# A change to a kernel

A Trainium2 kernel in raw Bass. Each change is traced through the code before it is run; then its result is given, and at the end why.

## The inputs

The reference program's inputs, by name, type and shape:

~~~text
L0_attn_hidden_states: float32 [8, 512, 128]
L0_attn_W_in: float32 [128, 256]
L0_attn_W_xproj: float32 [128, 40]
L0_attn_W_dt: float32 [8, 128]
L0_attn_b_dt: float32 [128]
L0_attn_A_log: float32 [128, 16]
L0_attn_D: float32 [128]
L0_attn_W_out: float32 [256, 128]
L0_attn_K_x: float32 [128, 1, 4]
L0_attn_b_x: float32 [128]
L0_attn_K_z: float32 [128, 1, 4]
L0_attn_b_z: float32 [128]
L0_ffn_router_w: float32 [16, 128]
L0_ffn_bias: float32 [16]
L0_ffn_gate_w: float32 [16, 128, 128]
L0_ffn_up_w: float32 [16, 128, 128]
L0_ffn_down_w: float32 [16, 128, 128]
L0_ffn_sh_gate_w: float32 [128, 256]
L0_ffn_sh_up_w: float32 [128, 256]
L0_ffn_sh_down_w: float32 [256, 128]
~~~

## The kernel

This version passes the check below. Parts that the changes do not touch are left out, as marked.

~~~python
import numpy as np
import concourse.bass as bass
from concourse import mybir
from contextlib import ExitStack
FP32 = mybir.dt.float32
F32R = mybir.dt.float32r
BF16 = mybir.dt.bfloat16
ALU = mybir.AluOpType
ACT = mybir.ActivationFunctionType
AX = mybir.AxisListType
P = 128
D = 128
BATCH, SEQ = 8, 512
TT = SEQ // P
E, NSH = 16, 2
NE = E + NSH
GROUPS, TOP_EXPERTS, TOP_GROUPS = 4, 4, 2
EPG = E // GROUPS
ROUTE_SCALE = 2.5
# ... lines 20 to 25 stand in the diff
         (-1.4247416849819245, 2.7021171047885773), (-2.3216944609803276, 0.4324090385033215))
LOG1P_SCALE = 0.00523258431847857
LN_STEPS = 2 * TT + 1
def run(pieces):
    for _ in pieces:
        pass
class Steps:
    def __init__(self, eng, sem, base):
        self.eng, self.sem, self.base, self.n = eng, sem, base, 0
    def do(self, ins):
        ins.then_inc(self.sem, 1)
        self.n += 1
    def settle(self):
        self.eng.wait_ge(self.sem, self.base + self.n)
    def settle_apart(self):
        self.settle()
        self.eng.sem_inc(self.sem, 1)
        self.n += 1
def program(nc, x_in, w_in, w_xproj, w_dt, b_dt, a_log, d_skip, w_out, k_x, b_x, k_z, b_z,
            router_w, route_bias, gate_w, up_w, down_w, sh_gate_w, sh_up_w, sh_down_w, out):
    ctx = ExitStack()
    with ctx:
        def sb(name, shape, dt=FP32):
            return ctx.enter_context(nc.sbuf_tensor(name, shape, dt))
        def sem(name):
# ... lines 51 to 57 stand in the diff
        xn = sb("xn", [P, TT, D])
        stats = sb("stats", [P, TT, 6])
        mean_var = sb("mean_var", [P, TT, 2])
        var_eps = sb("var_eps", [P, TT])
        rstd = sb("rstd", [P, TT])
        minus_half = sb("minus_half", [P, TT])
# ... lines 64 to 72 stand in the diff
        sg = sb("sg", [P, 2, SEQ])
        act = sb("act", [P, 2, SEQ])
        act_hi = sb("act_hi", [P, 3, SEQ], F32R)
# ... lines 76 to 82 stand in the diff
        pair_sum = sb("pair_sum", [P, TT * GROUPS, 6])
        g_score = sb("g_score", [P, TT, GROUPS])
        g_ge = sb("g_ge", [P, TT, GROUPS, GROUPS])
        g_gt = sb("g_gt", [P, TT, GROUPS, GROUPS])
        g_rank = sb("g_rank", [P, TT * GROUPS])
        g_in = sb("g_in", [P, TT * GROUPS])
        masked = sb("masked", [P, TT, E])
        top8 = sb("top8", [P, TT, 8])
        above = sb("above", [P, TT, E])
        tied = sb("tied", [P, TT, E])
        n_above = sb("n_above", [P, TT])
        tie_at = sb("tie_at", [P, TT, E])
# ... lines 95 to 101 stand in the diff
        w_xp = sb("w_xp", [P, RANK + 2 * NS])
        w_xp_t = sb("w_xp_t", [RANK, P])
        w_dt_sb = sb("w_dt_sb", [RANK, P])
        w_delta = sb("w_delta", [P, P])
# ... lines 106 to 110 left out
        a_log_sb = sb("a_log_sb", [P, NS])
        a_neg = sb("a_neg", [P, NS])
        log_consts = sb("log_consts", [P, 2 * len(LOG1P)])
        sel_n = sb("sel_n", [P, 2 * NS, P], BF16)
        x_pad = sb("x_pad", [P, SEQ + TAPS - 1])
        u = [sb(f"u{n}", [P, SEQ]) for n in range(2)]
        z = [sb(f"z{n}", [P, SEQ]) for n in range(2)]
        delta = [sb(f"delta{n}", [P, SEQ]) for n in range(2)]
        du = [sb(f"du{n}", [P, SEQ]) for n in range(2)]
        bc_parts = [sb(f"bc_parts{n}", [P, SEQ], BF16) for n in range(2)]
# ... lines 121 to 129 stand in the diff
class Phase:
    def __init__(self, nc, tag, own, **sems):
        self.nc, self.tag, self.own, self.sems = nc, tag, own, sems
        self.programs, self.started, self.buffer = {}, {}, {}
    def buffers(self):
        room = ExitStack()
        for name, shape, dt in self.own:
            self.buffer[name] = room.enter_context(self.nc.sbuf_tensor(f"{self.tag}_{name}", shape, dt))
# ... lines 138 to 163 left out
        @block.tensor
        def _(pe):
            stages("tensor", pe)
# ... lines 167 to 178 stand in the diff
        self.zeroed, self.consts = sem("zeroed"), sem("consts")
        self.selectors_done, self.edges, self.lo_pool = sem("selectors_done"), sem("edges"), sem("lo_pool")
        self.hi_done, self.lo_done, self.taps_done = sem("hi_done"), sem("lo_done"), sem("taps_done")
        self.xp_pe, self.xp_act, self.a_step = sem("xp_pe"), sem("xp_act"), sem("a_step")
    def load(self, sp):
        m = self.m
        x_sb, stage, x_in = m["x_sb"], m["stage"], m["x_in"]
        sp.dma_start(x_sb[:, 1], x_in[0].rearrange("(t p) d -> p t d", p=P)).then_inc(self.x_first, 16)
        sp.dma_start(m["router_sb"][:, :], m["router_w"]).then_inc(self.router_loaded, 16)
        sp.dma_start(m["bias_sb"][:, :, :],
                     m["route_bias"].partition_broadcast(P).unsqueeze(1).broadcast_to([P, TT, E])
                     ).then_inc(self.router_loaded, 16)
        for (a, b), done in zip(self.CHUNKS, self.experts_loaded):
            if a == 0:
                srcs = (m["sh_gate_w"].rearrange("d (q f) -> d q f", q=NSH),
                        m["sh_up_w"].rearrange("d (q f) -> d q f", q=NSH),
                        m["sh_down_w"].rearrange("(q f) d -> f q d", q=NSH))
            else:
# ... lines 197 to 203 stand in the diff
                 (m["taps_row"][:, 1].rearrange("p c k -> p (c k)"), m["k_z"].partition_broadcast(P)),
                 (m["w_xp"][:, :], m["w_xproj"]), (m["w_dt_sb"][:, :], m["w_dt"]),
                 (m["w_out_sb"][:, :, :], m["w_out"].rearrange("(h c) d -> c h d", h=2)),
                 (m["b_x_sb"][:, :], m["b_x"]), (m["b_z_sb"][:, :], m["b_z"]), (m["b_dt_sb"][:, :], m["b_dt"]),
                 (m["d_sb"][:, :], m["d_skip"]), (m["a_log_sb"][:, :], m["a_log"])]
        for dst, src in small:
            sp.dma_start(dst, src).then_inc(self.small_loaded, 16)
        self.small = 16 * len(small)
    def wait_small(self, eng):
# ... lines 213 to 226 stand in the diff
    def pool_zeros(self, pool):
        nc, m = self.nc, self.m
        for v in (m["act_hi"][:].bitcast(FP32), m["act_lo"][:].bitcast(FP32)):
            nc.gpsimd.memset(v, 0.0).then_inc(self.zeroed, 1)
# ... lines 231 to 243 stand in the diff
                  m["bc_parts"][1][:], m["u"][1][:], m["z"][1][:], m["y_sb"][:]):
            nc.gpsimd.memset(v, 0.0).then_inc(self.edges, 1)
        for n in range(self.DVE_CHUNKS, len(self.CHUNKS)):
            self.low_part(nc.gpsimd, pool, n, self.lo_pool)
        self.wait_small(pool)
        for h in range(2):
            for k in range(TAPS):
                nc.gpsimd.tensor_tensor(m["w_tap"][:, h, k, :], m["w_in_sb"][:, h, :], m["taps_row"][:, h, :, k],
                                        ALU.mult).then_inc(self.taps_done, 1)
# ... lines 253 to 258 left out
    def act_selector(self, ae, name, rows):
        m = self.m
        ae.wait_ge(self.selects, self.SELECTS)
        self.nc.scalar.activation(m[name][:], m[f"{name}_row"][:].unsqueeze(2).broadcast_to([P, rows, P]),
                                  ACT.Copy).then_inc(self.selectors_done, 1)
    def low_part(self, engine, queue, n, done):
# ... lines 265 to 267 left out
        engine.tensor_tensor(flat(self.m["w_lo"]), flat(self.m["stage"]),
                             flat(self.m["w_hi"]).bitcast(FP32), ALU.subtract).then_inc(done, 1)
# ... lines 270 to 277 left out
                pe.wait_ge(self.lo_done, n + 1)
            elif k == a:
                pe.wait_ge(self.lo_pool, n + 1 - self.DVE_CHUNKS)
# ... lines 281 to 287 stand in the diff
            if n == len(LOG1P) - 1:
                b *= LOG1P_SCALE
            zero.do(nc.vector.memset(m["log_consts"][:, 2 * n:2 * n + 1], a))
            zero.do(nc.vector.memset(m["log_consts"][:, 2 * n + 1:2 * n + 2], b))
        zero.settle()
        zero.do(nc.vector.memset(m["same_tile"][:, :, 0:1], 0.0))
        zero.settle()
    def pe_delta_weight(self, pe, bank):
        nc, m = self.nc, self.m
        self.wait_small(pe)
        nc.tensor.transpose(bank[0:RANK, 0, 0:P], m["w_xp"][:, 0:RANK], m["ident"][:, :]).then_inc(self.xp_pe, 1)
        pe.wait_ge(self.xp_act, 1)
        nc.tensor.matmul(bank[:, 1, 0:P], m["w_xp_t"][:, :], m["w_dt_sb"][:, :], start=True,
                         stop=True).then_inc(self.xp_pe, 1)
    def act_delta_weight(self, ae, bank):
        nc, m = self.nc, self.m
        ae.wait_ge(self.xp_pe, 1)
        nc.scalar.activation(m["w_xp_t"][:, :], bank[0:RANK, 0, 0:P], ACT.Copy).then_inc(self.xp_act, 1)
        ae.wait_ge(self.xp_pe, 2)
        nc.scalar.activation(m["w_delta"][:, :], bank[:, 1, 0:P], ACT.Copy).then_inc(self.xp_act, 1)
# ... lines 308 to 313 left out
def norm_stats(nc, steps, x_sb, slot, stats, mean_var, var_eps, ready):
    for t in range(TT):
        steps.do(nc.vector.bn_stats(stats[:, t, :], x_sb[:, slot, t, :]))
    yield
    steps.settle_apart()
    for t in range(TT):
        steps.do(nc.vector.bn_aggr(mean_var[:, t, :], stats[:, t, :]))
    steps.settle()
    nc.vector.tensor_scalar(var_eps[:, :], mean_var[:, :, 1], EPS, None, ALU.add).then_inc(ready, 1)
    yield
def norm_apply(nc, x_sb, slot, xn, mean_var, rstd, done):
# ... lines 325 to 347 stand in the diff
    down_done = sem("down_done")
    acc_read, ot_ready, x_added = sem("acc_read"), sem("ot_ready"), sem("x_added")
# ... lines 350 to 388 stand in the diff
                                            ALU.subtract).then_inc(lo_ready, 1)
        yield
    def scalar_program(ae):
        nc.scalar.preload_act_table_set("silu_and_others")
# ... lines 393 to 398 stand in the diff
                                 scale=0.5).then_inc(tanh_ready, 1)
        def read_acc(i):
            nc.scalar.activation(out_t[:, :], acc, ACT.Copy, scale=0.5).then_inc(acc_read, 1)
        copy_xt(0)
        if setup:
# ... lines 404 to 412 stand in the diff
            for q in range(2):
# ... lines 414 to 425 stand in the diff
                        nc.scalar.activation(act_hi[:, j % 3], act[:, j % 2], ACT.Copy).then_inc(hi_ready, 1)
# ... lines 427 to 439 stand in the diff
        read_acc(BATCH)
# ... lines 441 to 453 stand in the diff
        def route(r, first=False):
            s = Steps(dve, route_step, r * ROUTE_STEPS)
            flat = lambda a: a[:].rearrange("p t e -> p (t e)")
            grouped = lambda a: a[:].rearrange("p t (g e) -> p (t g) e", g=GROUPS)
            gs = g_score[:].rearrange("p t g -> p (t g)")
            dve.wait_ge(tanh_ready, r + 1)
            s.do(nc.vector.tensor_scalar(flat(score), flat(th), 0.5, 0.5, ALU.mult, ALU.add))
            s.settle()
            s.do(nc.vector.tensor_tensor(flat(biased), flat(score), flat(bias_sb), ALU.add))
            s.settle()
# ... lines 464 to 514 left out
            s.settle()
            yield
            s.do(nc.vector.tensor_tensor(picked[:], picked[:], above[:], ALU.add))
            s.settle()
            s.do(nc.vector.tensor_tensor(picked[:], picked[:], score[:], ALU.mult))
            s.settle()
            s.do(nc.vector.tensor_reduce(total[:], picked[:], AX.X, ALU.add))
            s.settle()
            yield
            s.do(nc.vector.tensor_scalar(total[:], total[:], 1e-20, None, ALU.add))
# ... lines 525 to 555 stand in the diff
                                    ALU.add).then_inc(x_added, 1)
        if setup:
            dve.wait_ge(setup.x_first, 16)
        run(stats_of(0, 1))
        if before_it:
            dve.wait_ge(before_it.sems["xt_ready"], BATCH + 2)
# ... lines 562 to 612 stand in the diff
    def tensor_program(pe):
        def transpose_xn(r):
            pe.wait_ge(xn_ready, TT * (r + 1))
            for t in range(TT):
                last = nc.tensor.transpose(misc[:, t * P:(t + 1) * P], xn[:, t, :], ident[:, :])
            last.then_inc(xt_ready, 1)
        def logits(r):
            pe.wait_ge(xt_copied, r + 1)
            for t in range(TT):
# ... lines 622 to 632 stand in the diff
            pe.wait_ge(lo_ready, i * NE + k + 1 + LAG)
            if k == 0:
                pe.wait_ge(acc_read, i + 1)
            dt = w_hi[:, j, 2, :], w_lo[:, j, 2, :]
            first, last = j == 0, j == NE - 1
            nc.tensor.matmul(acc, dt[0], act_hi[:, j % 3], start=first, stop=False, skip_group_check=True)
            nc.tensor.matmul(acc, dt[1], act_hi[:, j % 3], start=False, stop=False, skip_group_check=True)
            nc.tensor.matmul(acc, dt[0], act_lo[:, j % 3], start=False, stop=last,
                             skip_group_check=True).then_inc(down_done, 1)
        def transpose_out(i):
            pe.wait_ge(acc_read, i + 1)
            for t in range(TT):
                last = nc.tensor.transpose(misc[:, t * P:(t + 1) * P], out_t[:, t * P:(t + 1) * P], ident[:, :])
            last.then_inc(ot_ready, 1)
        def product(dst, n, k, q, new_row=None):
            if new_row is not None:
                pe.wait_ge(x_split, 2 * new_row + 1)
            nc.tensor.matmul(dst, w_hi[:, k, n, :], x_hi[:, q], start=True, stop=False)
            nc.tensor.matmul(dst, w_lo[:, k, n, :], x_hi[:, q], start=False, stop=False)
            if new_row is not None:
# ... lines 653 to 659 stand in the diff
        if setup:
            pe.wait_ge(setup.router_loaded, 32)
        logits(0)
        yield
        x_hi, x_lo = (phase.buffer[name] for name in ("x_hi", "x_lo"))
# ... lines 665 to 672 stand in the diff
                for k in range(NE):
                    g = i * NE + k
                    if setup:
                        setup.pe_wait_parts(pe, k)
                    pe.wait_ge(sg_ready, g + 1)
                    product(h_bank[:, k % 2], 0, k, q, i if k == 0 else None).then_inc(h_ready, 1)
                    if k < LAG:
# ... lines 680 to 706 stand in the diff
        transpose_out(BATCH)
    phase.programs = dict(sync=sync_program, gpsimd=gpsimd_program, scalar=scalar_program,
                          vector=vector_program, tensor=tensor_program)
    return phase
def mamba_phase(nc, ctx, m, setup, before_it):
    (x_sb, ident, xn, stats, mean_var, var_eps, rstd, minus_half, bank, w_tap, w_xp, w_delta, w_out_sb,
     b_x_sb, b_z_sb, b_dt_sb, d_sb, a_neg, log_consts, sel_n, x_pad, u, z, delta, du, bc_parts, y_sb, stage) = (
        m[n] for n in (
            "x_sb ident xn stats mean_var var_eps rstd minus_half bank w_tap w_xp w_delta w_out_sb b_x_sb "
            "b_z_sb b_dt_sb d_sb a_neg log_consts sel_n x_pad u z delta du bc_parts y_sb stage").split())
    b_bank, c_bank = bank[0], bank[1]
    y_acc, misc = bank[2][:, 0, :], bank[2][:, 1, :]
# ... lines 719 to 733 left out
    rest, second = m["xt"][:, :], m["c_t"][:, :]
    assert at[0] <= NE * 3 * P
    def sem(name):
        return ctx.enter_context(nc.semaphore(f"mb_{name}"))
    var_ready, rstd_ready, xn_ready, norm_step = (
        sem("var_ready"), sem("rstd_ready"), sem("xn_ready"), sem("norm_step"))
    xt_ready, xt_copied, conv_ready, gated = sem("xt_ready"), sem("xt_copied"), sem("conv_ready"), sem("gated")
    bc_ready, dt_ready = sem("bc_ready"), sem("dt_ready")
    first_part, rest_ready, second_part, parts_ready = (
        sem("first_part"), sem("rest_ready"), sem("second_part"), sem("parts_ready"))
# ... lines 744 to 750 left out
    x_added = sem("x_added")
# ... lines 752 to 756 left out
    phase = Phase(nc, "mb", [("states", [P, 2, 2, SEQ], FP32)], gated=gated, xt_ready=xt_ready)
# ... lines 758 to 760 left out
    def gpsimd_program(pool):
        def norm_root(r):
            pool.wait_ge(var_ready, r + 1)
            nc.gpsimd.tensor_tensor(rstd[:, :], var_eps[:, :], minus_half[:, :], ALU.pow).then_inc(rstd_ready, 1)
        def soft(r, q):
# ... lines 766 to 777 left out
            nc.gpsimd.tensor_tensor(du[q][:, :], delta[q][:, :], u[q][:, :], ALU.mult).then_inc(du_ready, 1)
# ... lines 779 to 795 left out
    def scalar_program(ae):
        def copy_xt(r):
            ae.wait_ge(xt_ready, r + 1)
            nc.scalar.activation(x_pad[:, 1:SEQ + 1], misc, ACT.Copy).then_inc(xt_copied, 1)
# ... lines 800 to 803 left out
        def parts(r, q):
            ae.wait_ge(bc_ready, r + 1)
            nc.scalar.activation(bc_parts[q][0:2 * NS, :], front[0:2 * NS, 0, :], ACT.Copy).then_inc(first_part, 1)
            yield
            ae.wait_ge(rest_ready, r + 1)
            nc.scalar.activation(second[0:2 * NS, :], rest[0:2 * NS, :], ACT.Copy).then_inc(second_part, 1)
            yield
            nc.scalar.activation(bc_parts[q][2 * NS:4 * NS, :], rest[0:2 * NS, :], ACT.Copy).then_inc(parts_ready, 1)
# ... lines 812 to 842 left out
        softening, splitting = soft(0), parts(0, 0)
# ... lines 844 to 846 left out
        ae.sem_inc(soft_act, ACT_SOFT - SQUARES)
# ... lines 848 to 852 left out
        with ae.Fori(0, BATCH // 2) as turn:
            for q in range(2):
                i = turn * 2 + q
                for n in range(PAIRS):
# ... lines 857 to 863 left out
                    if n == 2:
                        ae.wait_ge(soft_pool, (i + 1) * POOL_SOFT)
                        softening, splitting = soft(i + 1), parts(i + 1, 1 - q)
# ... lines 867 to 877 left out
    def vector_program(dve):
        def stats_of(r, slot):
            steps = Steps(dve, norm_step, r * LN_STEPS)
            return norm_stats(nc, steps, x_sb, slot, stats, mean_var, var_eps, var_ready)
        def apply_to(r, slot):
            dve.wait_ge(rstd_ready, r + 1)
            norm_apply(nc, x_sb, slot, xn, mean_var, rstd, xn_ready)
        def parts(r, q):
            dve.wait_ge(first_part, r + 1)
            nc.vector.tensor_tensor(rest[0:2 * NS, :], front[0:2 * NS, 0, :], bc_parts[q][0:2 * NS, :],
                                    ALU.subtract).then_inc(rest_ready, 1)
            yield
            dve.wait_ge(second_part, r + 1)
            nc.vector.tensor_tensor(bc_parts[q][4 * NS:6 * NS, :], rest[0:2 * NS, :], second[0:2 * NS, :],
                                    ALU.subtract).then_inc(parts_ready, 1)
            yield
        def first_soft():
# ... lines 895 to 904 left out
            nc.vector.tensor_tensor(du[0][:, :], delta[0][:, :], u[0][:, :], ALU.mult).then_inc(du_ready, 1)
        dve.sem_inc(scan_done, 2)
        dve.sem_inc(mul_done, 2)
        for credited in (sum_done, pair_added, out_ready, x_added):
            dve.sem_inc(credited, 1)
# ... lines 910 to 916 left out
        dve.wait_ge(xt_ready, 1)
        apply_to(1, 2)
        splitting = parts(0, 0)
# ... lines 920 to 922 left out
        def input_of(g, n, q):
            dve.wait_ge(b_ready, g + 1)
            dve.wait_ge(scan_done, g + 1)
            nc.vector.tensor_tensor(state_in[n % 2], du[q][:, :].unsqueeze(1).broadcast_to([P, 2, SEQ]),
                                    b_bank[:], ALU.mult).then_inc(in_done, 1)
        def finish_y(i, q):
            dve.wait_ge(sum_done, i * PAIRS + 2)
            dve.wait_ge(out_ready, i + 1)
            nc.vector.scalar_tensor_tensor(y_sb[:, :], u[q][:, :], d_sb[:, 0:1], y_acc,
                                           ALU.mult, ALU.add).then_inc(y_ready, 1)
        dve.wait_ge(du_ready, 1)
        input_of(0, 0, 0)
        with dve.Fori(0, BATCH // 2) as turn:
            for q in range(2):
                i = turn * 2 + q
                splitting = parts(i + 1, 1 - q)
                for n in range(PAIRS):
# ... lines 940 to 956 left out
                    nc.vector.tensor_tensor(state_c[:, n % 2], states[:, n % 2], c_bank[:],
                                            ALU.mult).then_inc(mul_done, 1)
# ... lines 959 to 962 left out
                    if n == 5:
                        dve.wait_ge(out_ready, i + 2)
                        nc.vector.tensor_tensor(x_sb[:, i], x_sb[:, i],
                                                misc.rearrange("p (t d) -> p t d", t=TT),
                                                ALU.add).then_inc(x_added, 1)
                    if n == 6:
                        dve.wait_ge(xt_ready, i + 2)
# ... lines 970 to 972 left out
        dve.wait_ge(out_ready, BATCH + 2)
        nc.vector.tensor_tensor(x_sb[:, BATCH], x_sb[:, BATCH], misc.rearrange("p (t d) -> p t d", t=TT),
                                ALU.add).then_inc(x_added, 1)
        dve.wait_ge(x_added, BATCH + 2)
    def tensor_program(pe):
        def transpose_xn(r):
            pe.wait_ge(x_added, r)
            pe.wait_ge(xn_ready, TT * (r + 1))
            for t in range(TT):
                last = nc.tensor.transpose(misc[:, t * P:(t + 1) * P], xn[:, t, :], ident[:, :])
            last.then_inc(xt_ready, 1)
        def conv(r, h, taps):
            pe.wait_ge(xt_copied, r + 1)
            for k in taps:
                last = nc.tensor.matmul(front[:, h, :], w_tap[:, h, k, :], x_pad[:, k:k + SEQ],
                                        start=(k == 0), stop=(k == TAPS - 1))
            if TAPS - 1 in taps:
                last.then_inc(conv_ready, 1)
# ... lines 991 to 997 left out
        def spread(dst, i, n, q, c):
            for s in range(2):
                last = nc.tensor.matmul(dst[:, s, :], sel_n[:, c * NS + 2 * n + s, :], bc_parts[q][:, :],
# ... lines 1001 to 1006 left out
        def project_out(i, q, tiles):
            pe.wait_ge(y_ready, i + 1)
            for t in tiles:
                cols = slice(t * P, (t + 1) * P)
                nc.tensor.matmul(misc[:, cols], y_sb[:, cols], w_out_sb[:, 0, :], start=True, stop=False)
                last = nc.tensor.matmul(misc[:, cols], z[1 - q][:, cols], w_out_sb[:, 1, :], start=False,
                                        stop=True)
            if TT - 1 in tiles:
                last.then_inc(out_ready, 1)
# ... lines 1016 to 1022 stand in the diff
        project_bc(0, 0)
        project_delta(0, 0)
        pe.wait_ge(soft_act, 2)
        conv(0, 1, range(TAPS))
        transpose_xn(1)
        pe.wait_ge(parts_ready, 2)
        spread(b_bank, 0, 0, 0, 0).then_inc(b_ready, 1)
        pe.wait_ge(zeroed, 3)
        nc.tensor.matmul(y_acc, ident[:, :], state_c[:, 1, 0, :], start=True, stop=False, skip_group_check=True)
        with pe.Fori(0, BATCH // 2) as turn:
            for q in range(2):
# ... lines 1034 to 1041 left out
                for n in range(PAIRS):
# ... lines 1043 to 1046 left out
                    else:
                        pe.wait_ge(parts_ready, 2 * (i + 2))
                        spread(b_bank, i, 0, 1 - q, 0).then_inc(b_ready, 1)
                    if n == 3:
                        pe.wait_ge(xt_copied, i + 2)
# ... lines 1052 to 1056 left out
                    spread(c_bank, i, n, q, 1).then_inc(c_ready, 1)
# ... lines 1058 to 1064 left out
        pe.wait_ge(xt_copied, BATCH + 2)
        project_out(BATCH, 0, range(TT))
    phase.programs = dict(sync=sync_program, gpsimd=gpsimd_program, scalar=scalar_program,
                          vector=vector_program, tensor=tensor_program)
# ... lines 1069 to 1094 left out
~~~

## The check

Each version is built for the chip and then run in the instruction-level simulator with its race detector on. The run must end, and the outputs must be finite and agree with the reference within bounds. A version can fail by a data race, a semaphore race, a deadlock, NaN or inf, wrong values, a read of memory that it has not written, or a refusal by the build. The simulator fills memory that was never written with NaN and refuses most reads of bytes that still belong to an earlier tile. The race detector takes semaphore waits and drains, with what follows from them, as order. Queue order serves between TensorE's matmuls and transposes, except in the row-tile case below; on another engine it does not order a compute instruction's write after an earlier compute instruction's read, whatever the distance. It also counts as data races, when nothing orders them, two engines on one PSUM bank and 32-partition quadrant, reads included; two matmuls from different row tiles of one tiling mode into one bank and quadrant; and two Pool instructions in which different Q7 cores both read or both write the same 16 partitions, the cores being counted from each operand's start partition. A wait on an engine's compute instruction covers its earlier compute instructions. Most reads of SBUF or PSUM bytes last written under another tensor's name are refused, padding included.

## Change 1, to the kernel above

~~~diff
--- before.py
+++ after.py
@@ -20,6 +20,7 @@
 NS, RANK, TAPS = 16, 8, 4
 EPS = 1e-5
 LAG = 3
+C_SLOTS = 8
 PARTS = 3
 PAIRS = NS // 2
 LOG1P = ((1.009357526868805, 1.1060679102671753), (-0.08225465651132796, 3.2574848537500833),
@@ -51,7 +52,6 @@
             return ctx.enter_context(nc.semaphore(name))
         x_sb = sb("x_sb", [P, BATCH + 3, TT, D])
         ident = sb("ident", [P, P])
-        ident_bf = sb("ident_bf", [P, P], BF16)
         w_hi = sb("w_hi", [P, NE, 3, P], F32R)
         w_lo = sb("w_lo", [P, NE, 3, P], F32R)
         stage = sb("stage", [P, NE, 3, P])
@@ -64,9 +64,7 @@
         bank = [ctx.enter_context(nc.psum_tensor(f"bank{n}", [P, 2, SEQ], FP32)) for n in range(4)]
         router_sb = sb("router_sb", [P, E])
         bias_sb = sb("bias_sb", [P, TT, E])
-        sel_e_row = sb("sel_e_row", [P, E], BF16)
         sel_n_row = sb("sel_n_row", [P, 2 * NS], BF16)
-        sel_e = sb("sel_e", [P, E, P], BF16)
         before = sb("before", [P, GROUPS, GROUPS])
         same_tile = sb("same_tile", [P, TT, E])
         xt = sb("xt", [P, SEQ])
@@ -76,7 +74,9 @@
         act_lo = sb("act_lo", [P, 3, SEQ], F32R)
         out_t = sb("out_t", [P, SEQ])
         c_t = sb("c_t", [P, SEQ], BF16)
-        c_parts = sb("c_parts", [P, TT, P], BF16)
+        c_rows = sb("c_rows", [E, SEQ])
+        c_ring = sb("c_ring", [P, C_SLOTS, SEQ])
+        c_dram = nc.dram_tensor("c_dram", (2, BATCH, E, SEQ), FP32, kind="Internal").ap()
         th = sb("th", [P, TT, E])
         score = sb("score", [P, TT, E])
         biased = sb("biased", [P, TT, E])
@@ -95,7 +95,6 @@
         picked = sb("picked", [P, TT, E])
         total = sb("total", [P, TT])
         comb = sb("comb", [P, TT, E])
-        rest = sb("rest", [P, TT, E])
         w_in_sb = sb("w_in_sb", [P, 2, P])
         taps_row = sb("taps_row", [P, 2, P, TAPS])
         w_tap = sb("w_tap", [P, 2, TAPS, P])
@@ -121,9 +120,9 @@
         y_sb = sb("y_sb", [P, SEQ])
         shared = dict(locals())
         setup = Setup(nc, ctx, shared)
-        f1 = moe_phase(nc, ctx, "f1", shared, setup, None, None)
+        f1 = moe_phase(nc, ctx, "f1", shared, setup, c_dram[0], None, None)
         mamba = mamba_phase(nc, ctx, shared, setup, f1)
-        f2 = moe_phase(nc, ctx, "f2", shared, None, out, mamba)
+        f2 = moe_phase(nc, ctx, "f2", shared, None, c_dram[1], out, mamba)
         for phase, following in ((f1, mamba), (mamba, f2), (f2, None)):
             with phase.buffers():
                 run_block(nc, phase, following)
@@ -167,12 +166,12 @@
 class Setup:
     CHUNKS = [(0, NSH), (NE - LAG, NE), (NSH, 6), (6, 10), (10, NE - LAG)]
     DVE_CHUNKS = 3
-    SELECTS = 2 * (1 + PARTS)
+    SELECTS = 1 + PARTS
     def __init__(self, nc, ctx, m):
         self.nc, self.m = nc, m
         def sem(name):
             return ctx.enter_context(nc.semaphore(name))
-        self.x_first, self.x_rest = sem("x_first"), sem("x_rest")
+        self.x_first, self.x_second, self.x_rest = sem("x_first"), sem("x_second"), sem("x_rest")
         self.router_loaded, self.small_loaded = sem("router_loaded"), sem("small_loaded")
         self.experts_loaded = [sem(f"experts_loaded{n}") for n in range(len(self.CHUNKS))]
         self.idents, self.halves, self.selects = sem("idents"), sem("halves"), sem("selects")
@@ -197,7 +196,9 @@
                 srcs = [m[n][a - NSH:b - NSH].rearrange("e r c -> r e c") for n in ("gate_w", "up_w", "down_w")]
             for n, src in enumerate(srcs):
                 sp.dma_start(stage[:, a:b, n, :], src).then_inc(done, 16)
-        sp.dma_start(x_sb[:, 2:BATCH + 1], x_in[1:BATCH].rearrange("b (t p) d -> p b t d", p=P)
+            if a == 0:
+                sp.dma_start(x_sb[:, 2], x_in[1].rearrange("(t p) d -> p t d", p=P)).then_inc(self.x_second, 16)
+        sp.dma_start(x_sb[:, 3:BATCH + 1], x_in[2:BATCH].rearrange("b (t p) d -> p b t d", p=P)
                      ).then_inc(self.x_rest, 16)
         small = [(m["w_in_sb"][:, :, :], m["w_in"].rearrange("d (h c) -> d h c", h=2)),
                  (m["taps_row"][:, 0].rearrange("p c k -> p (c k)"), m["k_x"].partition_broadcast(P)),
@@ -213,14 +214,12 @@
         eng.wait_ge(self.small_loaded, self.small)
     def pool_first(self, pool):
         nc, m = self.nc, self.m
-        for v in (m["ident"], m["ident_bf"]):
-            nc.gpsimd.memset(v[:], 0.0).then_inc(self.idents, 1)
+        nc.gpsimd.memset(m["ident"][:], 0.0).then_inc(self.idents, 1)
         nc.gpsimd.memset(m["before"][:], 1.0).then_inc(self.idents, 1)
         nc.gpsimd.memset(m["minus_half"][:], -0.5).then_inc(self.halves, 1)
-        pool.wait_ge(self.idents, 3)
-        for v in (m["ident"], m["ident_bf"]):
-            nc.gpsimd.affine_select(out=v[:], in_=v[:], compare_op=ALU.not_equal, fill=1.0, base=0,
-                                    pattern=[[-1, P]], channel_multiplier=1).then_inc(self.idents, 1)
+        pool.wait_ge(self.idents, 2)
+        nc.gpsimd.affine_select(out=m["ident"][:], in_=m["ident"][:], compare_op=ALU.not_equal, fill=1.0, base=0,
+                                pattern=[[-1, P]], channel_multiplier=1).then_inc(self.idents, 1)
         nc.gpsimd.affine_select(out=m["before"][:], in_=m["before"][:], compare_op=ALU.is_gt, fill=0.0, base=0,
                                 pattern=[[1, GROUPS], [-1, GROUPS]], channel_multiplier=0).then_inc(self.idents, 1)
         pool.wait_ge(self.halves, 1)
@@ -231,13 +230,12 @@
     def pool_second(self, pool):
         nc, m = self.nc, self.m
         steps = Steps(pool, self.selects, 0)
-        for v in (m["sel_e_row"], m["sel_n_row"]):
-            steps.do(nc.gpsimd.memset(v[:], 0.0))
+        row = m["sel_n_row"]
+        steps.do(nc.gpsimd.memset(row[:], 0.0))
         for part in range(PARTS):
             steps.settle()
-            for v, rows in ((m["sel_e_row"], E), (m["sel_n_row"], 2 * NS)):
-                steps.do(nc.gpsimd.affine_select(out=v[:], in_=v[:], compare_op=ALU.not_equal, fill=1.0,
-                                                 base=-part * rows, pattern=[[-1, rows]], channel_multiplier=1))
+            steps.do(nc.gpsimd.affine_select(out=row[:], in_=row[:], compare_op=ALU.not_equal, fill=1.0,
+                                             base=-part * 2 * NS, pattern=[[-1, 2 * NS]], channel_multiplier=1))
         steps.settle()
         assert steps.n == self.SELECTS
         for v in (m["x_pad"][:, 0:1], m["x_pad"][:, SEQ + 1:SEQ + TAPS - 1], m["bc_parts"][0][:],
@@ -281,7 +279,7 @@
     def dve_zeros(self, dve):
         nc, m = self.nc, self.m
         zero = Steps(dve, self.consts, 0)
-        for v in (m["x_sb"][:, 0], m["x_sb"][:, BATCH + 1:], m["c_parts"][:]):
+        for v in (m["x_sb"][:, 0], m["x_sb"][:, BATCH + 1:]):
             zero.do(nc.vector.memset(v, 0.0))
         zero.do(nc.vector.memset(m["same_tile"][:], 1.0))
         for n, (a, b) in enumerate(LOG1P):
@@ -325,23 +323,23 @@
     for t in range(TT):
         nc.vector.tensor_scalar(xn[:, t, :], x_sb[:, slot, t, :], mean_var[:, t, 0:1], rstd[:, t:t + 1],
                                 ALU.subtract, ALU.mult).then_inc(done, 1)
-def moe_phase(nc, ctx, tag, m, setup, out, before_it):
-    (x_sb, ident, ident_bf, w_hi, w_lo, xn, stats, mean_var, var_eps, rstd, minus_half, bank, router_sb,
-     bias_sb, sel_e, before, same_tile, xt, sg, act, act_hi, act_lo, out_t, c_t, c_parts, th,
+def moe_phase(nc, ctx, tag, m, setup, c_dram, out, before_it):
+    (x_sb, ident, w_hi, w_lo, xn, stats, mean_var, var_eps, rstd, minus_half, bank, router_sb,
+     bias_sb, before, same_tile, xt, sg, act, act_hi, act_lo, out_t, c_rows, c_ring, th,
      score, biased, pair_sum, g_score, g_ge, g_gt, g_rank, g_in, masked, top8, above, tied, n_above, tie_at,
-     picked, total, comb, rest) = (m[n] for n in (
-         "x_sb ident ident_bf w_hi w_lo xn stats mean_var var_eps rstd minus_half bank router_sb bias_sb "
-         "sel_e before same_tile xt sg act act_hi act_lo out_t c_t c_parts th score biased "
-         "pair_sum g_score g_ge g_gt g_rank g_in masked top8 above tied n_above tie_at picked total comb "
-         "rest").split())
-    h_bank, u_bank, c_bank = (bank[n] for n in range(3))
+     picked, total, comb) = (m[n] for n in (
+         "x_sb ident w_hi w_lo xn stats mean_var var_eps rstd minus_half bank router_sb bias_sb "
+         "before same_tile xt sg act act_hi act_lo out_t c_rows c_ring th score biased "
+         "pair_sum g_score g_ge g_gt g_rank g_in masked top8 above tied n_above tie_at picked total comb"
+         ).split())
+    h_bank, u_bank, s_bank = (bank[n] for n in range(3))
     acc, misc = bank[3][:, 0, :], bank[3][:, 1, :]
-    misc_bf = misc.bitcast(BF16)
     def sem(name):
         return ctx.enter_context(nc.semaphore(f"{tag}_{name}"))
-    h_ready, u_ready, cb_ready = sem("h_ready"), sem("u_ready"), sem("cb_ready")
+    h_ready, u_ready = sem("h_ready"), sem("u_ready")
     sg_ready = sem("sg_ready")
     w_done = sem("w_done")
+    c_loaded = [sem(f"c_loaded{n}") for n in range(C_SLOTS)]
     act_ready = sem("act_ready")
     hi_ready = sem("hi_ready")
     lo_ready = sem("lo_ready")
@@ -350,39 +348,67 @@
     var_ready, rstd_ready, xn_ready = sem("var_ready"), sem("rstd_ready"), sem("xn_ready")
     xt_ready, xt_copied, logits_ready, tanh_ready = (
         sem("xt_ready"), sem("xt_copied"), sem("logits_ready"), sem("tanh_ready"))
-    parts_ready, ct_ready, ct_copied, x_split = (
-        sem("parts_ready"), sem("ct_ready"), sem("ct_copied"), sem("x_split"))
+    comb_ready, ct_ready, ct_copied, ct_stored, x_split = (
+        sem("comb_ready"), sem("ct_ready"), sem("ct_copied"), sem("ct_stored"), sem("x_split"))
     norm_step, route_step, stored = sem("norm_step"), sem("route_step"), sem("stored")
-    ROUTE_STEPS = 34
+    ROUTE_STEPS = 30
     phase = Phase(nc, tag, [("x_hi", [P, 2, SEQ], F32R), ("x_lo", [P, 2, SEQ], F32R)], w_done=w_done)
     def sync_program(sp):
         if setup:
             setup.load(sp)
         yield
+        rows = None if out is None else out.rearrange("b (t p) d -> b p t d", p=P)
+        for i in range(BATCH):
+            sp.wait_ge(ct_copied, i + 1)
+            sp.dma_start(c_dram[i], c_rows[:, :]).then_inc(ct_stored, 16)
+            sp.wait_ge(ct_stored, 16 * (i + 1))
+            for e in range(E):
+                r = i * E + e
+                if r >= C_SLOTS:
+                    sp.wait_ge(w_done, r + 1)
+                sp.dma_start(c_ring[:, e % C_SLOTS, :], c_dram[i, e].partition_broadcast(P)
+                             ).then_inc(c_loaded[e % C_SLOTS], 16)
+                if out is not None and i and e == E - 4:
+                    sp.wait_ge(x_added, i + 1)
+                    sp.dma_start(rows[i - 1], x_sb[:, i]).then_inc(stored, 16)
         if out is not None:
-            rows = out.rearrange("b (t p) d -> b p t d", p=P)
-            with sp.Fori(0, BATCH) as i:
-                sp.wait_ge(x_added, i + 2)
-                sp.dma_start(rows[i], x_sb[:, i + 1]).then_inc(stored, 16)
+            sp.wait_ge(x_added, BATCH + 1)
+            sp.dma_start(rows[BATCH - 1], x_sb[:, BATCH]).then_inc(stored, 16)
             sp.wait_ge(stored, 16 * BATCH)
         yield
     def gpsimd_program(pool):
         def norm_root(r):
             pool.wait_ge(var_ready, r + 1)
             nc.gpsimd.tensor_tensor(rstd[:, :], var_eps[:, :], minus_half[:, :], ALU.pow).then_inc(rstd_ready, 1)
+        def norm_rows(r, slot):
+            pool.wait_ge(rstd_ready, r + 1)
+            pool.wait_ge(xt_ready, r)
+            for t in range(TT):
+                nc.gpsimd.tensor_scalar(xn[:, t, :], x_sb[:, slot, t, :], mean_var[:, t, 0:1], rstd[:, t:t + 1],
+                                        ALU.subtract, ALU.mult).then_inc(xn_ready, 1)
+        def low_x(r, q):
+            pool.wait_ge(x_split, 2 * r + 1)
+            nc.gpsimd.tensor_tensor(x_lo[:, q], xt[:, :], x_hi[:, q].bitcast(FP32),
+                                    ALU.subtract).then_inc(x_split, 1)
         if setup:
             setup.pool_first(pool)
             setup.pool_zeros(pool)
         norm_root(0)
-        yield
+        norm_root(1)
+        yield
+        x_hi, x_lo = (phase.buffer[name] for name in ("x_hi", "x_lo"))
         if setup:
             setup.pool_second(pool)
         with pool.Fori(0, BATCH // 2) as turn:
             for q in range(2):
                 i = turn * 2 + q
                 for k in range(NE):
-                    if k == 3:
-                        norm_root(i + 1)
+                    if k == 4:
+                        low_x(i + 1, 1 - q)
+                    if k == 15:
+                        norm_root(i + 2)
+                    if k == 16:
+                        norm_rows(i + 2, i + 3)
                     g = i * NE + k
                     pool.wait_ge(hi_ready, g + 1)
                     nc.gpsimd.tensor_tensor(act_lo[:, k % 3], act[:, k % 2], act_hi[:, k % 3].bitcast(FP32),
@@ -393,6 +419,12 @@
         def copy_xt(r):
             ae.wait_ge(xt_ready, r + 1)
             nc.scalar.activation(xt[:, :], misc, ACT.Copy).then_inc(xt_copied, 1)
+        def high_x(q):
+            nc.scalar.activation(x_hi[:, q], misc, ACT.Copy).then_inc(x_split, 1)
+        def copy_ct(r):
+            ae.wait_ge(ct_ready, r + 1)
+            ae.wait_ge(ct_stored, 16 * r)
+            nc.scalar.activation(c_rows[:, :], misc[0:E, :], ACT.Copy).then_inc(ct_copied, 1)
         def tanh(r):
             ae.wait_ge(logits_ready, r + 1)
             nc.scalar.activation(th[:].rearrange("p t e -> p (t e)"), misc[:, 0:TT * E], ACT.Tanh,
@@ -404,9 +436,12 @@
             setup.act_high_parts(ae, [0])
         tanh(0)
         yield
+        x_hi = phase.buffer["x_hi"]
         if setup:
             setup.act_high_parts(ae, [1])
-            setup.act_selector(ae, "sel_e", E)
+        ae.wait_ge(ct_ready, 1)
+        nc.scalar.activation(c_rows[:, :], misc[0:E, :], ACT.Copy).then_inc(ct_copied, 1)
+        if setup:
             setup.act_high_parts(ae, [2, 3, 4])
             setup.act_selector(ae, "sel_n", 2 * NS)
         with ae.Fori(0, BATCH // 2) as turn:
@@ -414,12 +449,13 @@
                 i = turn * 2 + q
                 for k in range(NE):
                     g = i * NE + k
-                    if k == 1:
-                        ae.wait_ge(ct_ready, i + 1)
-                        nc.scalar.activation(c_t[:, :], misc_bf[:, 0:SEQ], ACT.Copy).then_inc(ct_copied, 1)
                     ae.wait_ge(h_ready, g + 1)
-                    ae.wait_ge(act_ready, g + 1)
-                    nc.scalar.activation(sg[:, k % 2], h_bank[:, k % 2], ACT.Silu).then_inc(sg_ready, 1)
+                    if k < NSH:
+                        ae.wait_ge(act_ready, g + 1)
+                        nc.scalar.activation(sg[:, k % 2], h_bank[:, k % 2], ACT.Silu).then_inc(sg_ready, 1)
+                    else:
+                        ae.wait_ge(w_done, i * E + (k - NSH) + C_SLOTS - 1)
+                        nc.scalar.activation(s_bank[:, k % 2], h_bank[:, k % 2], ACT.Silu).then_inc(sg_ready, 1)
                     for j in ([k - 1] if k else []) + ([k] if k == NE - 1 else []):
                         ae.wait_ge(act_ready, i * NE + j + 3)
                         ae.wait_ge(down_done, i * NE + j + LAG - 1)
@@ -427,13 +463,16 @@
                     if k == LAG - 1:
                         ae.wait_ge(down_done, i * NE + LAG + 1)
                         read_acc(i)
-                    if k == 6:
+                    if k == 3:
                         ae.wait_ge(x_split, 2 * i + 2)
                         copy_xt(i + 1)
-                    if k == 8:
+                        high_x(1 - q)
+                    if k == 5:
                         tanh(i + 1)
-        if setup:
-            setup.act_delta_weight(ae, c_bank)
+                    if k == 14:
+                        copy_ct(i + 1)
+        if setup:
+            setup.act_delta_weight(ae, s_bank)
         yield
         ae.wait_ge(down_done, BATCH * NE + LAG + 1)
         ae.wait_ge(ot_ready, BATCH)
@@ -441,13 +480,16 @@
     def vector_program(dve):
         x_hi, x_lo = (phase.buffer.get(name) for name in ("x_hi", "x_lo"))
         dve.sem_inc(sg_ready, 2)
-        dve.sem_inc(w_done, 2)
+        dve.sem_inc(w_done, C_SLOTS)
         dve.sem_inc(act_ready, 2)
         dve.sem_inc(lo_ready, LAG)
         dve.sem_inc(down_done, 1)
         def stats_of(r, slot):
             steps = Steps(dve, norm_step, r * LN_STEPS)
             return norm_stats(nc, steps, x_sb, slot, stats, mean_var, var_eps, var_ready)
+        def apply_first(r):
+            dve.wait_ge(xt_ready, r)
+            apply_to(r, r + 1)
         def apply_to(r, slot):
             dve.wait_ge(rstd_ready, r + 1)
             norm_apply(nc, x_sb, slot, xn, mean_var, rstd, xn_ready)
@@ -525,31 +567,19 @@
             s.settle()
             s.do(nc.vector.reciprocal(total[:], total[:]))
             s.settle()
-            s.do(nc.vector.scalar_tensor_tensor(comb[:], picked[:], ROUTE_SCALE,
-                                                total[:].unsqueeze(2).broadcast_to([P, TT, E]),
-                                                ALU.mult, ALU.mult))
-            s.settle()
-            yield
             if not first:
                 dve.wait_ge(ct_ready, r)
-            s.do(nc.vector.tensor_copy(c_parts[:, :, 0:E], comb[:]))
-            s.settle()
-            s.do(nc.vector.tensor_tensor(rest[:], comb[:], c_parts[:, :, 0:E], ALU.subtract))
-            s.settle()
-            s.do(nc.vector.tensor_copy(c_parts[:, :, E:2 * E], rest[:]))
-            s.settle()
-            nc.vector.tensor_tensor(c_parts[:, :, 2 * E:3 * E], rest[:], c_parts[:, :, E:2 * E],
-                                    ALU.subtract).then_inc(parts_ready, 1)
+            nc.vector.scalar_tensor_tensor(comb[:], picked[:], ROUTE_SCALE,
+                                           total[:].unsqueeze(2).broadcast_to([P, TT, E]),
+                                           ALU.mult, ALU.mult).then_inc(comb_ready, 1)
             assert s.n == ROUTE_STEPS, s.n
             yield
-        def split_x(r, q):
-            dve.wait_ge(xt_copied, r + 1)
-            nc.vector.tensor_copy(x_hi[:, q], xt[:, :]).then_inc(x_split, 1)
-            yield
-            dve.wait_ge(x_split, 2 * r + 1)
-            nc.vector.tensor_tensor(x_lo[:, q], xt[:, :], x_hi[:, q].bitcast(FP32),
+        def split_first():
+            dve.wait_ge(xt_copied, 1)
+            nc.vector.tensor_copy(x_hi[:, 0], xt[:, :]).then_inc(x_split, 1)
+            dve.wait_ge(x_split, 1)
+            nc.vector.tensor_tensor(x_lo[:, 0], xt[:, :], x_hi[:, 0].bitcast(FP32),
                                     ALU.subtract).then_inc(x_split, 1)
-            yield
         def add_rows(i):
             dve.wait_ge(ot_ready, i + 1)
             nc.vector.tensor_tensor(x_sb[:, i], x_sb[:, i], misc.rearrange("p (t d) -> p t d", t=TT),
@@ -562,51 +592,56 @@
         apply_to(0, 1)
         if setup:
             setup.dve_zeros(dve)
+            dve.wait_ge(setup.x_second, 16)
+        dve.wait_ge(xn_ready, TT)
+        run(stats_of(1, 2))
+        if setup:
             dve.wait_ge(setup.router_loaded, 32)
-            dve.wait_ge(setup.idents, 6)
-        if setup:
-            run(split_x(0, 0))
+            dve.wait_ge(setup.idents, 4)
+        if setup:
+            split_first()
             setup.dve_low_parts(dve, [0])
             run(route(0, first=True))
         yield
         if not setup:
             x_hi, x_lo = (phase.buffer[name] for name in ("x_hi", "x_lo"))
-            run(split_x(0, 0))
+            split_first()
             run(route(0, first=True))
+        apply_first(1)
         if setup:
             setup.dve_low_parts(dve, range(1, setup.DVE_CHUNKS))
             dve.wait_ge(setup.x_rest, 16)
         with dve.Fori(0, BATCH // 2) as turn:
             for q in range(2):
                 i = turn * 2 + q
-                norming, routing, splitting = stats_of(i + 1, i + 2), route(i + 1), split_x(i + 1, 1 - q)
+                norming, routing = stats_of(i + 2, i + 3), route(i + 1)
                 for k in range(NE):
                     g = i * NE + k
                     dve.wait_ge(sg_ready, g + 3)
                     if k >= NSH:
-                        r = i * E + (k - NSH)
-                        dve.wait_ge(cb_ready, r + 1)
-                        nc.vector.tensor_tensor(sg[:, k % 2], sg[:, k % 2], c_bank[:, k % 2],
+                        e = k - NSH
+                        r = i * E + e
+                        dve.wait_ge(c_loaded[e % C_SLOTS], i * (16 * E // C_SLOTS) + 16 * (e // C_SLOTS + 1))
+                        dve.wait_ge(act_ready, g + 1)
+                        nc.vector.tensor_tensor(sg[:, k % 2], s_bank[:, k % 2], c_ring[:, e % C_SLOTS, :],
                                                 ALU.mult).then_inc(w_done, 1)
                     dve.wait_ge(u_ready, g + 1)
                     if k >= NSH:
-                        dve.wait_ge(w_done, r + 3)
+                        dve.wait_ge(w_done, r + 1 + C_SLOTS)
                     dve.wait_ge(lo_ready, g + LAG - 1)
                     nc.vector.tensor_tensor(act[:, k % 2], sg[:, k % 2], u_bank[:, k % 2],
                                             ALU.mult).then_inc(act_ready, 1)
-                    if k in (1, 2):
+                    if k == 6:
+                        next(routing)
+                    if 6 <= k <= 12:
+                        next(routing)
+                    if k == 7:
+                        add_rows(i)
+                    if k == 13:
                         next(norming)
-                    if k == 4:
-                        dve.wait_ge(xt_ready, i + 1)
-                        apply_to(i + 1, i + 2)
-                    if k == 5:
-                        add_rows(i)
-                    if k in (7, 8):
-                        next(splitting)
-                    if k == 9:
-                        next(routing)
-                    if 9 <= k <= 16:
-                        next(routing)
+                    if k == 14:
+                        dve.wait_ge(xn_ready, TT * (i + 2))
+                        next(norming)
         yield
         add_rows(BATCH)
         dve.wait_ge(x_added, BATCH + 1)
@@ -622,11 +657,11 @@
                 last = nc.tensor.matmul(misc[:, t * E:(t + 1) * E], xt[:, t * P:(t + 1) * P],
                                         router_sb[:, :], start=True, stop=True)
             last.then_inc(logits_ready, 1)
-        def transpose_parts(r):
+        def transpose_comb(r):
             pe.wait_ge(tanh_ready, r + 1)
-            pe.wait_ge(parts_ready, r + 1)
+            pe.wait_ge(comb_ready, r + 1)
             for t in range(TT):
-                last = nc.tensor.transpose(misc_bf[:, t * P:(t + 1) * P], c_parts[:, t, :], ident_bf[:, :])
+                last = nc.tensor.transpose(misc[0:E, t * P:(t + 1) * P], comb[:, t, :], ident[:, :])
             last.then_inc(ct_ready, 1)
         def down(i, k):
             j = k % NE
@@ -653,7 +688,7 @@
                 pe.wait_ge(x_split, 2 * new_row + 2)
             return nc.tensor.matmul(dst, w_hi[:, k, n, :], x_lo[:, q], start=False, stop=True)
         if setup:
-            pe.wait_ge(setup.idents, 6)
+            pe.wait_ge(setup.idents, 4)
         else:
             pe.wait_ge(before_it.sems["gated"], 2 * (BATCH + 1))
         transpose_xn(0)
@@ -665,8 +700,8 @@
         if setup:
             pe.wait_ge(setup.zeroed, 2)
             pe.wait_ge(setup.hi_done, 1)
-            pe.wait_ge(setup.selectors_done, 1)
         nc.tensor.matmul(acc, w_hi[:, 0, 2, :], act_hi[:, 1], start=True, stop=True)
+        transpose_comb(0)
         with pe.Fori(0, BATCH // 2) as turn:
             for q in range(2):
                 i = turn * 2 + q
@@ -680,27 +715,23 @@
                         down(i, k - LAG)
                     pe.wait_ge(act_ready, g + 1)
                     product(u_bank[:, k % 2], 1, k, q).then_inc(u_ready, 1)
-                    if k == 0:
-                        transpose_parts(i)
-                    if k >= NSH:
-                        r = i * E + (k - NSH)
-                        pe.wait_ge(ct_copied, i + 1)
-                        pe.wait_ge(w_done, r + 1)
-                        nc.tensor.matmul(c_bank[:, k % 2], sel_e[:, k - NSH, :], c_t[:, :], start=True,
-                                         stop=True).then_inc(cb_ready, 1)
                     if k >= LAG:
                         down(i, k - LAG)
+                    if k == 2:
+                        pe.wait_ge(ct_copied, i + 1)
+                        transpose_xn(i + 1)
                     if k == 4:
-                        pe.wait_ge(ct_copied, i + 1)
+                        pe.wait_ge(x_split, 2 * i + 3)
+                        logits(i + 1)
+                    if k == 6:
+                        pe.wait_ge(tanh_ready, i + 2)
                         transpose_out(i)
-                    if k == 6:
+                    if k == 13:
                         pe.wait_ge(x_added, i + 1)
-                        transpose_xn(i + 1)
-                    if k == 8:
-                        logits(i + 1)
-        if setup:
-            pe.wait_ge(w_done, BATCH * E + 2)
-            setup.pe_delta_weight(pe, c_bank)
+                        transpose_comb(i + 1)
+        if setup:
+            pe.wait_ge(w_done, BATCH * E + C_SLOTS)
+            setup.pe_delta_weight(pe, s_bank)
         for k in range(-LAG, 0):
             down(BATCH, k)
         yield
@@ -1016,7 +1047,7 @@
         setup.wait_small(pe)
         pe.wait_ge(setup.taps_done, 2 * TAPS)
         pe.wait_ge(setup.xp_act, 2)
-        pe.wait_ge(before_it.sems["w_done"], BATCH * E + 2)
+        pe.wait_ge(before_it.sems["w_done"], BATCH * E + C_SLOTS)
         transpose_xn(0)
         yield
         conv(0, 0, range(TAPS))
~~~

### Trace

1. The diff, in order.
 - Constant `C_SLOTS = 8`. `ident_bf`, `sel_e_row`, `sel_e`, `c_parts`, `rest` go; `c_rows` [16,512], `c_ring` [128,8,512] and the internal DRAM tensor `c_dram` (2,8,16,512) come.
 - Setup: `SELECTS` 8 to 4, new `x_second`, `x_rest` covers slots 3..8, `idents` total 6 to 4.
 - moe: `c_bank` becomes `s_bank` (bank[2]), now written by ScalarE; `ROUTE_STEPS` 34 to 30.
 - sync streams combine rows through DRAM to the ring, with `c_loaded[8]`; stores are unrolled.
 - Pool gains `low_x`, `norm_rows`, and roots one row further ahead; ScalarE gains `high_x`, `copy_ct`.
 - VectorE: `stats_of(i+2)`, a moved routing; TensorE: moved transposes; mamba waits `w_done` 136.

2. Space. `c_ring` adds 16384 bytes per partition and `c_rows` 2048. Removed: `ident_bf` 256, `sel_e` 4096, `sel_e_row` 32, `c_parts` 1024, `rest` 256, in all 5664. Net growth is 12768 bytes. The printed declarations are incomplete (lines 106 to 110 are left out), so the total cannot be formed. The large visible ones: `x_sb` 11·2048=22528, `w_hi`, `w_lo`, `stage` 3·27648=82944, `sg`, `act` 8192, `act_hi`, `act_lo` 12288, `out_t`, `xt`, `xn` 6144, `w_tap` 4096, `taps_row` 4096, `sel_n` 8192, `u,z,delta,du` 16384, `y_sb`, `x_pad`, `bc_parts` 6156, phase buffer 8192, `w_in_sb`, `w_out_sb`, weights about 4000, ring and rows 18432. These come near 202 KB against about 212992 bytes, with small tensors of about 6 KB more. It is tight, but no overflow is shown.

3. Removed name `rest` in moe: mamba uses `rest, second = m["xt"][:, :], m["c_t"][:, :]`, and `c_t` is still declared. Its BF16 half is written in mamba before use. Nothing printed uses the removed names.

4. Idents. Pool increments: ident memset 1, before memset 2, wait 2, selects 3 and 4. VectorE and TensorE wait 4. All four are Pool increments, so the full count closes it. Selector: memset plus three selects gives 4 = `SELECTS`, with bases 0, -32, -64. `selectors_done` loses the `sel_e` increment; mamba's wait on it may lie in an omitted line (991 to 997, 1001 to 1006). Only `pe.wait_ge(setup.selectors_done, 1)` is printed, and it is removed. If mamba waited for 2, the count would now stop at 1, but f1's ScalarE work for `sel_n` ends before the f1 block does; no printed mamba wait decides this.

5. ROUTE_STEPS. Old tail counted steps: comb, copy, subtract, copy, that is 4, with the last being `parts_ready`. New comb goes to `comb_ready`, so 34-4=30. The yields: the old route used one extra `next` at k=9 plus 9..16, in all 9 resumes. The comb/c_parts split removed one yield, leaving 8; new code does one at 6 plus 6..12, in all 8. The counts match.

6. Norm chain. `stats_of(0)` and `apply_to(0,1)`; then `dve.wait_ge(xn_ready, 4)` before `run(stats_of(1,2))`, which overwrites `stats` and `mean_var`. That wait covers the applies that read `mean_var`. `var_eps` is overwritten after Pool's root 0: VectorE waited `rstd_ready` 1 in `apply_to`. Root 1 overwrites `rstd` while the VectorE applies of row 0 may read it? Root 1 waits `var_ready` 2, attached after `stats_of(1)`, itself after `xn_ready` 4. Closed. x_second covers slot 2 in f1. `x_second` is on a dedicated semaphore.

7. Row 1: `apply_first(1)` waits `xt_ready` 1 and `rstd_ready` 2, and writes `xn` to `xn_ready` 8. In the loop, i=0: TensorE at k=2 `transpose_xn(1)` waits 8. VectorE at k=14 waits `xn_ready` 4·(i+2)=8 before the second `next(norming)`, but at k=13 the first `next` runs bn_stats into `stats`. Readers of `stats` were the earlier bn_aggr, settled. The second part writes `mean_var`; for i=1 its last readers are Pool's `norm_rows(2,3)` at k=16 of i=0, giving `xn_ready` 12 = 4·3. Closed. Pool k=15 `norm_root(i+2)` waits `var_ready` i+3, which VectorE issues at k=14. Does Pool's root overwrite `rstd` while its readers finish? i=0: readers are VectorE's row-1 applies, `xn_ready` 8 waited by VectorE before bn_aggr, transitively before `var_ready` 3. i=1: readers are Pool's own row-2 applies, waited by VectorE at 12. Closed.
 `norm_rows(r)` waits `xt_ready` r=2 at i=0, given by `transpose_xn(1)` at k=2. `x_sb` slot i+3: i=0 slot 3, loaded by `x_rest`; Pool reads it after `rstd_ready` 3, itself behind the VectorE bn_stats after `x_rest`. For i=7 the slot is 10, and `x_sb` has 11 slots, zeroed in f1 by dve_zeros (BATCH+1..). Last use i=7 `stats_of(9, 10)` is in range. `norm_step` bases r·9 stay consecutive, 0 to 9.
 In the f1 phase, however, f1 now computes row 9: `xn_ready` reaches 4·10 with no VectorE/TensorE reader, and mamba writes `xn` later. Who orders Pool's row-9 writes against mamba's `apply_to(0, ...)` on `xn`? Mamba's early VectorE part overlaps f1's end: it waits `rstd_ready` of mamba, produced by Pool after its f1 work in queue order, and a wait on Pool's instruction covers earlier ones. Mamba's `stats_of` writes `stats` after VectorE's own settled bn_aggr, but it writes `mean_var` while Pool's `norm_rows(9,10)` reads it. What orders it? VectorE at i=7, k=17 waits `lo_ready` g+LAG-1 = 143+2=145; initial credit 3, Pool increments through k=16 give 3+143=146, so 145 covers k=15 of i=7 (g=142, value 146 needs g=142). The `norm_rows` call is at Pool k=16, just before its act_lo for g=142. 145 is met by g=141, before `norm_rows`. After the loop: `add_rows(BATCH)` and `x_added`. `ot_ready` 9 comes from `transpose_out(8)`, behind `acc_read` 9, behind ScalarE's wait `down_done` 8·18+4=148 = all 147 downs plus credit 1. The last down waits `lo_ready` for g=143, which follows Pool's `norm_rows`. So `dve.wait_ge(x_added, BATCH + 1)` is behind Pool's reads, and mamba's later VectorE writes come after it unless omitted lines start mamba earlier. The printed mamba code runs after `x_first`-like waits not shown; closed where printed.

8. Ring. DMA r for slot e%8: for r≥8 sync waits `w_done` r+1. Credit is 8, so value r+1 means r-7 multiplies, that is items 0..r-8: the previous user of that slot. VectorE wait for i, e: i·32+16·(e//8+1): i=0,e=0 gives 16; e=8 gives 32; i=1,e=0 gives 48. One DMA per semaphore is in flight, since the next follows `w_done` that follows the full count. For `w_done` increments by VectorE only. `c_rows` store: `ct_copied` i+1, then `ct_stored` 16(i+1) before reading DRAM. `copy_ct(r)` waits `ct_stored` 16r before overwriting. Ordered. At i=0,e=12: no store. `x_added` i+1 is met at k=7 of item i; sync at e=12 waits r-8=e 4, k=6, no cycle; row i-1 slot i matches `add_rows(i)`. x_sb slot 0 gets `add_rows(0)`, unsaved.

9. ScalarE Silu into `s_bank`, half k%2. Each half is one 2 KiB bank. It waits `w_done` i·16+(k-2)+7: i=0,k=2 gives 7 (credit only); k=4 gives 9, one multiply, k=2, the same half. i=1,k=2 gives 23 = 15 multiplies; the same half's last reader is k=16, the 15th. Closed. VectorE's multiply reads only one PSUM input, then `act` reads `u_bank`. Two PSUM-engine conflicts on `h_bank` are guarded by `sg_ready` g+1 as before: credit 2, so g-1 Silus, that half's last.
 `sg` half: VectorE writes at k≥2 after `act_ready` g+1 (act g-2 done). For k<2 ScalarE writes `sg` after `act_ready` g+1. Closed.

10. misc bank order in i=0. transpose_comb(0) after tanh 1 and comb 1; ScalarE copies, `ct_copied` 1. k=2: transpose_xn(1) waits it. ScalarE k=3 `copy_xt(1)` waits `x_split` 2, then `high_x(1)` reads misc, incrementing `x_split` to 3. TensorE k=4 waits `x_split` 3, then logits. Pool `low_x(1)` at k=4 waits 3 and gives 4. It reads `xt`, written by the ScalarE copy before. `x_hi` half 0's last reader at i=1: item 0... products of row i-1 use half 1-q; at ScalarE k=3 of i, those preceded transpose_xn at k=2 of i. Closed. `tanh` at k=5, TensorE k=6 waits tanh 2 then transpose_out(0). `acc_read` 1: initial read at k=2. VectorE k=7 add_rows(0), `x_added` 1. k=13 transpose_comb(1) waits 1 and `comb_ready` 2 (VectorE k=12). ScalarE k=14 copies. Next k=2 waits `ct_copied` 2.
 `xt` overwrite at next k=3: Pool's low_x read is covered by `x_split` 2i+2; logits' read precedes `tanh`, run by ScalarE itself at k=5, behind `logits_ready`. Closed.

11. Deadlock of k=6 routing: VectorE `route` first waits `tanh_ready` i+2; ScalarE issues it at k=5 after logits at TensorE k=4. ScalarE's k=5 body needs `act_ready` i·18+4+3, VectorE act for k=4: earlier. TensorE k=4 logits need ScalarE k=3, which needs j=2: `act_ready` of k=2. No cycle. TensorE at k=6 waits tanh after u(6). VectorE k=7 add_rows comes after act 7, needing u(7) after transpose_out. Pool k=4 low_x waits ScalarE k=3. TensorE k=13 waits comb from VectorE k=12 with its own act 12; u_ready 13 was issued. ScalarE k=14 needs h 14, after that transpose. Pool k=16 root needs VectorE k=14. VectorE k=14's wait is on the prior item's Pool. At i=0, Pool `x_split` wait 2·1+1. Fine.
 The `x_split` counter: is its wait ambiguous between engines? VectorE 1, 2; ScalarE 3, Pool 4, ordered: ScalarE waits 2i+2 before incrementing. Closed. `transpose_comb(0)` in f1 reads `comb`; route(1) writes after `ct_ready` 1. `ct_stored` and `c_dram` in f2 use a separate index. `route` f1 with `dve.wait_ge(ct_ready, r)` at k=12 of i: row i's transpose at k=13 earlier item. Closed.

12. First ring use starts after the sync `yield`, where copies wait in turn. The Pool program's `norm_root(1)` before its yield needs VectorE `stats_of(1,2)`; in f2 VectorE runs that before its yield as well, waiting only `xn_ready` 4. f2 `xn`: VectorE's row-0 applies against mamba's transposes are covered by `xt_ready` BATCH+2. In f2's `stats_of(1, 2)`, slot 2 was added by mamba's VectorE long before, waited through `x_added`. TensorE's `misc` in mamba-to-f2 waits "gated" as before.

13. The end of f1: mamba's TensorE waits `w_done` 136 = 8·16+8, right. `pe_delta_weight` writes `s_bank` after 136: last VectorE read done, and it follows the Silus. ScalarE's last read of ring semaphores is absent. `act_delta_weight` matches.

14. Weighing. No fault follows from the printed lines. The riskiest new access is Pool's `norm_rows` reading `mean_var` and `rstd` for later rows, closed by `dve.wait_ge(xn_ready, TT * (i + 2))` and, at the phase end, by `x_added`. The SBUF total, grown by 12768 bytes, and any omitted `selectors_done` wait in mamba remain unproved. The forecast is a pass.

Verdict before the run: it passes the check (chance of passing: 68 in 100).

### Result

The version failed with a data race.

~~~text
RaceCondition: Single-core race (core 0)
WRITE(mean_var) without proper synchronization with prior op READ(mean_var) which is Pool instruction #222, but this WRITE is only synchronized with Pool instructions through #221.
Prior Instruction I-609 :  PL TensorScalarPtr out=[dt.float32@xn_set:[[512, 128], [1, 128]]] in=[dt.float32@x_sb_set:R[Pool_tmp_614][[5632, 128], [1, 128]], dt.float32@mean_var_set:[[8, 128], [1, 1]], dt.float32@rstd_set:[[4, 128], [1, 1]]] op0=AluOpType.subtract reverse0=False op1=AluOpType.mult reverse1=False apply_transpose=False is_tensor_scalar_addr=False is_scalar_tensor_tensor=False is_tensor_tensor_scan=False negate_second_output=False  update:S[f1_xn_ready]++1
Current Instruction I-1993 : DVE BNStatsAggregate out=[dt.float32@mean_var_set:[[8, 128], [1, 2]]] in=[dt.float32@stats_set:[[24, 128], [1, 6]]]  update:S[mb_norm_step]++1
~~~

## Trying a fix

The message sets a VectorE `bn_aggr` write of `mean_var`, counted on `mb_norm_step`, against Pool instruction #222, a read counted on `f1_xn_ready`. That read is in the added `norm_rows(i + 2, i + 3)` at k = 16. In f1's last item VectorE's final `lo_ready` wait asks for 145: credit 3 plus 142 `act_lo` writes, the last at k = 15, which fits #221. Step 7 relied on `x_added`, but `add_rows(BATCH)` stands behind the second `yield`, and mamba's first part likely runs before it; `run_block` is left out. A repair can put VectorE behind row 9's Pool instructions before that `yield`. `xn_ready` ends at TT * (BATCH + 2) = 40. A wait there covers both moe phases and also orders mamba's later writes of `rstd` and `xn`.

~~~diff
--- before.py
+++ after.py
@@ -643,4 +643,5 @@
                         dve.wait_ge(xn_ready, TT * (i + 2))
                         next(norming)
+        dve.wait_ge(xn_ready, TT * (BATCH + 2))
         yield
         add_rows(BATCH)
~~~

Rows 0 and 1 give 8 increments and Pool's rows 2 to 9 give 32, so 40 is reached exactly. Pool's last rows need `rstd_ready` 10 and `xt_ready` 9, both supplied inside the loop, so no cycle arises. Mamba's `var_ready` then also carries the order to its write of `rstd`. No space is added. The remaining risk is a fault later in mamba or f2, such as a left-out wait on `selectors_done`; a pass is more likely. Chance of passing: 85 in 100.

The patched version passed the check.

The run confirms the cure: the check accepts the wait for 40 before the `yield`, though the version was not run on a chip. That mamba's head runs before `add_rows(BATCH)` was a guess at the left-out `run_block`; the pass fits it. The cost is that VectorE can enter mamba's head only after Pool's row 9, whose result f1 never transposes. In f2 no next phase follows, so the wait is not needed there.

## Why change 1 failed

The check's rule decides the case: only a semaphore wait or a drain, with what follows from it, orders VectorE's write after Pool's read, and a wait on an engine's compute instruction covers that engine's earlier compute instructions and none of its later ones. Before the change VectorE itself ran these applies, and its own later `settle_apart` waits covered their reads of `mean_var`.

A chip would probably show no error (not run). Row 9 is never transposed in f1, so its value is dead. Mamba's `xn` writes follow its `rstd_ready`; per the Trainium skill's GPSIMD page each core finishes its share before the next instruction, and the semaphore joins all eight.

The trace in hindsight. Step 7 met the exact pair and asked "What orders it?". Apart from a slip that sets k = 15 of i = 7 at g = 142 (it is g = 141), it counted `lo_ready` rightly and found it short of `norm_rows`. It then closed the question with a wait that stands after the second `yield`, in f1's tail.

The step assumed without checking that mamba's head follows that tail. Three printed things pointed the other way: `run_block(nc, phase, following)`, the bare `yield` before the printed tails of ScalarE, VectorE and TensorE, and mamba's TensorE head waiting on `w_done` rather than on any tail semaphore. Mamba's row 0 statistics also need only slot 1 (its printed `apply_to(1, 2)` pairs row r with slot r + 1), while the tail finishes slot 8.

The remark that mamba runs "after `x_first`-like waits not shown" had no support, and step 14 repeated the false closing by `x_added`. Step 7's argument for `xn`, through mamba's `rstd_ready`, holds. Step 11 has a slip, "Pool k=16 root": the root stands at k = 15, as step 7 says, and nothing in the deadlock argument changes. The counts of 30 route steps, 8 resumes and `w_done` 136 hold.

To carry over. When a change moves a read of a shared buffer to another engine in a loop whose phases overlap, take the last trip and find the wait, direct or through other engines, that puts the next phase's first write of the buffer behind that read. A wait placed after a `yield` counts only once the interleaving puts it before that write.
